# A change to a kernel

A Trainium2 kernel in raw Bass. Each change is traced through the code before it is run; then its result is given, and at the end why.

## The inputs

The reference program's inputs, by name, type and shape:

~~~text
x: float32 [3125, 256]
src: int32 [53125]
dst: int32 [53125]
edge_weight: float32 [53125]
L1_gnn_W_heads: float32 [8, 64, 256]
L1_gnn_b_heads: float32 [8, 64]
L1_gnn_a_heads: float32 [8, 128]
L1_gnn_g_heads: float32 [8, 64]
L1_gnn_beta_heads: float32 [8, 64]
L1_gnn_W_out: float32 [256, 512]
L1_gnn_b_out: float32 [256]
L1_gnn_a_out: float32 [512]
L1_gnn_g_out: float32 [256]
L1_gnn_beta_out: float32 [256]
~~~

## The kernel

This version passes the check below. Parts that the changes do not touch are left out, as marked.

~~~python
import concourse.bass as bass
from concourse import mybir
from contextlib import ExitStack
F32 = mybir.dt.float32
I32 = mybir.dt.int32
BF16 = mybir.dt.bfloat16
FP16 = mybir.dt.float16
U16 = mybir.dt.uint16
ALU = mybir.AluOpType
ACT = mybir.ActivationFunctionType
AX = mybir.AxisListType
P = 128
N = 3125
C = 256
HALF = C // 2
E = 53125
HEADS, D = 8, 64
HD = HEADS * D
T = -(-N // P)
LAST = N - (T - 1) * P
COLS = -(-E // P)
TAIL = E - (P - 1) * COLS
GP = 2
GROUPS = (E + T * (GP * P - 1)) // (GP * P)
CHUNKS = GROUPS * GP
QUAD = 4
QUADS = CHUNKS // QUAD
UNROLL = 4
SLOTS = UNROLL * QUAD
TILE_AT = 2
# ... lines 31 to 35 left out
PAD_CHUNKS = -(-COLS // P)
PITCH = CHUNKS + PAD_CHUNKS
REC = 4
BLOCK = 5
EPS = 1e-5
ALPHA = 0.2
assert CHUNKS % SLOTS == 0 and COLS % SLOTS == 0 and CHUNKS <= 512 and ROUNDS % 2 == 1 and RING * 4 == SLOTS
assert T % BLOCK == 0 and SORT_ROUNDS > 2 * (T // 2)
def build(nc, x, src, dst, edge_weight, W_heads, b_heads, a_heads, g_heads, beta_heads,
          W_out, b_out, a_out, g_out, beta_out, out):
    ctx = ExitStack()
    with ctx:
        def sb(name, shape, dt=F32):
            return ctx.enter_context(nc.sbuf_tensor(name, shape, dt))
        def sem(name):
            return ctx.enter_context(nc.semaphore(name))
        ctx.enter_context(nc.allow_non_contiguous_dma(reason="small weight vectors"))
        bank = [ctx.enter_context(nc.psum_tensor(f"bank{i}", [P, 512], F32)) for i in range(8)]
        table_a = nc.dram_tensor("table_a", (T * P, HALF), F32, kind="Internal").ap()
        table_b = nc.dram_tensor("table_b", (T * P, HALF), F32, kind="Internal").ap()
        records = nc.dram_tensor("records", (P * PITCH, REC), F32, kind="Internal").ap()
        table_1 = nc.dram_tensor("table_1", (T * P, W1), F32, kind="Internal").ap()
        table_2 = nc.dram_tensor("table_2", (T * P, W2), F32, kind="Internal").ap()
        iota_f = sb("iota_f", [P, 512])
        iota_lane = sb("iota_lane", [P, P], BF16)
        iota_chunk = sb("iota_chunk", [P, CHUNKS], FP16)
        row_i = sb("row_i", [P, 1], I32)
        row_f = sb("row_f", [P, 1])
        ident = sb("ident", [P, P])
        before = sb("before", [P, P])
# ... lines 66 to 76 stand in the diff
        final = carve(6 * HD, 4, C)
# ... lines 78 to 83 stand in the diff
        lo_i, tile_f, pos, pos_i = row_of(0).bitcast(I32), row_of(1), row_of(2), row_of(3).bitcast(I32)
        rank = row_of(4, 2 * COLS).rearrange("p (a c) -> p a c", a=2)
        w_b = row_of(6, COLS // 2).bitcast(BF16)
        s_odd = row_of(4, CHUNKS)
# ... lines 88 to 90 left out
        head_mean = scratch2[:, at:at + T * HEADS].rearrange("p (t h) -> p t h", h=HEADS)
        head_var = scratch2[:, at + T * HEADS:at + 2 * T * HEADS].rearrange("p (t h) -> p t h", h=HEADS)
        xs = sb("xs", [P, T, C])
        work = sb("work", [P, T, HD])
        stats = sb("stats", [P, T, 6])
        mv = sb("mv", [P, T, 2])
        rstd = sb("rstd", [P, T])
        nbias = sb("nbias", [P, T])
        norm = work[:, :, 0:C]
        acc = {"S": work[:, :, C:C + HALF + 1], "D": work[:, :, 0:HALF + 1]}
        s_src1 = sb("s_src1", [P, T, HEADS])
        s_src2 = sb("s_src2", [P, T, 1])
        given = sb("given", [P, 11, COLS])
# ... lines 104 to 108 left out
        count = sb("count", [P, T])
        cap_i = sb("cap_i", [P, T], I32)
        cap = sb("cap", [P, T])
        cap_sum = sb("cap_sum", [P, T])
# ... lines 113 to 119 stand in the diff
        oh_w = sort_ring[:, :, CHUNKS:CHUNKS + 3 * P].rearrange("p r (f c) -> p r f c", c=P)
        oh_i1 = sort_ring[:, :, CHUNKS + 3 * P:CHUNKS + 4 * P].bitcast(FP16)
        oh_i2 = sort_ring[:, :, CHUNKS + 4 * P:CHUNKS + 5 * P]
        oh_lane = sort_ring[:, :, CHUNKS + 5 * P:CHUNKS + 6 * P]
        by_dst = sb("by_dst", [P, CHUNKS, REC])
        s_lo = {"S": sb("s_lo_S", [P, CHUNKS]), "D": by_dst[:, :, 2]}
        s_idx = {"S": sb("s_idx_S", [P, CHUNKS], I32), "D": by_dst[:, :, 1].bitcast(I32)}
        s_w = {"S": sb("s_w_S", [P, CHUNKS]), "D": by_dst[:, :, 0]}
        rdeg = sb("rdeg", [P, T, 1])
        idx_now = sb("idx_now", [P, 2, SLOTS], I32)
        rec_now = sb("rec_now", [P, 2, SLOTS, REC])
# ... lines 131 to 133 left out
        rec = held[:, 0:REC * COLS].rearrange("p (c f) -> p c f", f=REC)
        rec_row = held[:, REC * COLS:(REC + 1) * COLS].bitcast(I32)
# ... lines 136 to 138 left out
        oh = sb("oh", [P, SLOTS, P])
        oh_flat = oh[:, :, :].rearrange("p a c -> p (a c)")
        wh = oh_flat[:, 0:4 * C].rearrange("p (k c) -> p k c", c=C)
        wo = oh_flat[:, 4 * C:4 * C + 2 * HD].rearrange("p (k c) -> p k c", c=HD)
        score = sb("score", [P, 2, QUAD * HEADS])
        lrelu = sb("lrelu", [P, 2, QUAD * HEADS])
        e_att = sb("e_att", [P, 2, QUAD * HEADS])
        gains = sort_ring[:, :, :].rearrange("p r c -> p (r c)")[:, 0:6 * (HD + C)].bitcast(F32)
        gh, betah = gains[:, 0:HD], gains[:, HD:2 * HD]
        go, betao = gains[:, 2 * HD:2 * HD + C], gains[:, 2 * HD + C:2 * (HD + C)]
        bias = {"1": gains[:, 2 * (HD + C):2 * (HD + C) + HD], "2": gains[:, 2 * (HD + C) + HD:3 * (HD + C)]}
        whT = sb("whT", [P, 2, HD])
        ah = sb("ah", [P, 4 * 2 * HEADS])
        ahT = sb("ahT", [P, 2, 2 * HEADS])
        bh_col = sb("bh_col", [P, 4])
        bah = sb("bah", [1, 2 * HEADS])
        woT = sb("woT", [P, 4, C])
        ao = sb("ao", [P, 4])
        aoT = sb("aoT", [P, 4, 2])
# ... lines 158 to 163 stand in the diff
        q_gains = sem("q_gains")
        iota_made = sem("iota_made")
        consts_made = sem("consts_made")
        dve_chain = sem("dve_chain")
        act_chain = sem("act_chain")
        pool_chain = sem("pool_chain")
# ... lines 170 to 175 stand in the diff
        rec_ready = sem("rec_ready")
        rec_staged = sem("rec_staged")
        scattered = [sem(f"scattered{i}") for i in range(2)]
# ... lines 179 to 185 left out
        moments_ready = sem("moments_ready")
# ... lines 187 to 190 left out
        tab_1 = [sem(f"tab_1{i}") for i in range(2)]
# ... lines 192 to 195 left out
        oh_ready = {o: sem(f"oh_ready_{o}") for o in "SD12"}
        sum_ready = {o: sem(f"sum_ready_{o}") for o in "12"}
        sum_free = {o: sem(f"sum_free_{o}") for o in "SD12"}
# ... lines 199 to 204 stand in the diff
        msg_ready = {o: sem(f"msg_ready_{o}") for o in "12"}
        featT_psum = {o: sem(f"featT_psum_{o}") for o in "12"}
        featT_ready = {o: sem(f"featT_ready_{o}") for o in "12"}
        dense_psum = {o: sem(f"dense_psum_{o}") for o in "12"}
# ... lines 209 to 220 left out
        def tile_numbers(engine, o, at, n):
            return nc.values_load_multi_w_load_instructions(
                group_tile[o][0:1, bass.ds(at, n)], engines=[engine], min_val=0, max_val=T - 1,
                skip_runtime_bounds_check_because="clamped to T - 1 when made")[1]
        block = ctx.enter_context(nc.Block())
# ... lines 226 to 240 stand in the diff
            for q in range(2):
                for s in range(2):
                    sp.dma_start(ah[D * q:D * q + D, q + HEADS * s:q + HEADS * s + 18 * 3 + 1:18],
                                 a_heads.rearrange("(k q) (s d) -> q s d k", q=2, s=2)[q, s]).then_inc(q_weights, 16)
            sp.dma_start(bh_col[:, :], b_heads.rearrange("(k q) d -> (q d) k", q=2)).then_inc(q_weights, 16)
            sp.dma_start(wo[:, :, :], W_out.rearrange("(k p) f -> p k f", p=P)).then_inc(q_weights, 16)
            sp.dma_start(ao[:, :], a_out.rearrange("(a p) -> p a", p=P)).then_inc(q_weights, 16)
            sp.dma_start(bo_col[:, :], b_out.rearrange("(k p) -> p k", p=P)).then_inc(q_weights, 16)
            sp.wait_ge(normed, T)
            for table, half in ((table_a, 0), (table_b, 1)):
                sp.dma_start(table.rearrange("(t p) c -> p t c", p=P),
                             work[:, :, half * HALF:(half + 1) * HALF]).then_inc(tab_ab, 16)
            for u in range(2):
                sp.wait_ge(scattered[u], 16 * SLOTS * (SORT_ROUNDS // 2))
            sp.dma_start(by_dst[:, :, :], records.rearrange("(p c) f -> p c f", p=P)[:, 0:CHUNKS, :]).then_inc(q_by_dst, 16)
            sp.wait_ge(edges_sorted, 1)
            sp.dma_start(bias["1"], b_heads.rearrange("h d -> (h d)").partition_broadcast(P)).then_inc(q_gains, 16)
            sp.dma_start(bias["2"], b_out.partition_broadcast(P)).then_inc(q_gains, 16)
            sp.dma_start(gh[:, :], g_heads.rearrange("h d -> (h d)").partition_broadcast(P)).then_inc(q_gains, 16)
            sp.dma_start(betah[:, :], beta_heads.rearrange("h d -> (h d)").partition_broadcast(P)).then_inc(q_gains, 16)
            sp.dma_start(go[:, :], g_out.partition_broadcast(P)).then_inc(q_gains, 16)
            sp.dma_start(betao[:, :], beta_out.partition_broadcast(P)).then_inc(q_gains, 16)
            for o, table, width, landed in (("1", table_1, W1, tab_1), ("2", table_2, W2, tab_2)):
                for t in range(T):
                    sp.wait_ge(dense_dve[o], t + 1)
                    sp.dma_start(table[t * P:(t + 1) * P, :], stage[:, t % 2, 0:width]).then_inc(landed[t % 2], 16)
            for t in range(T):
                n = P if t < T - 1 else LAST
                sp.wait_ge(final_ready, t + 1)
                sp.dma_start(out[t * P:t * P + n, :], final[0:n, t % 4, :]).then_inc(q_out[t % 4], 16)
            for k in range(4):
                sp.wait_ge(q_out[k], 16 * ((T + 3 - k) // 4))
        @block.gpsimd
# ... lines 274 to 279 stand in the diff
            def gather(table, to, u, b):
                nc.gpsimd.indirect_dma_start(
                    out=to, out_offset=None, in_=table[:, :],
                    in_offset=bass.IndirectOffsetOnAxis(ap=idx_now[:, u, b:b + 1], axis=0),
# ... lines 284 to 295 left out
            def gather_layer1(o, table, width):
# ... lines 297 to 299 left out
                round_indices(phase, "S", 0, phase % 2)
                for b in range(SLOTS):
                    gather(table, to(b), phase % 2, b)
                with pool.Fori(0, ROUNDS // 2) as i:
                    for u in range(2):
                        r, side = i * 2 + (u + 1), (phase + u + 1) % 2
                        round_indices(phase, "S", r, side)
# ... lines 307 to 310 left out
            pool.wait_ge(q_zero, 16)
            pool.wait_ge(rec_ready, 1)
            def scatter(r, u, first):
                if not first:
                    pool.wait_ge(scattered[u], r * (8 * SLOTS) - u * (8 * SLOTS))
                nc.gpsimd.tensor_copy(rec_now[:, u, :, :].rearrange("p c f -> p (c f)"),
                                      rec[:, bass.ds(r * SLOTS, SLOTS), :].rearrange("p c f -> p (c f)")).then_inc(rec_staged, 1)
                nc.gpsimd.tensor_copy(idx_now[:, u, :], rec_row[:, bass.ds(r * SLOTS, SLOTS)]).then_inc(rec_staged, 1)
# ... lines 319 to 336 left out
            def clear(o, t, width):
                pool.wait_ge(featT_psum[o], t + 1)
                nc.gpsimd.memset(work[:, t, 0:width], 0.0).then_inc(acc_cleared, 1)
            for t in range(T):
                clear("1", t, HD)
            pool.wait_ge(tab_1[0], 16 * ((T + 1) // 2))
            pool.wait_ge(tab_1[1], 16 * (T // 2))
            gather_layer1("1", table_1, W1)
            pool.wait_ge(q_gains, 16 * 6)
            for t in range(T):
                pool.wait_ge(head_sum, t + 1)
                y = work[:, t, :].rearrange("p (h d) -> p h d", h=HEADS)
                nc.gpsimd.tensor_tensor(y, y, head_mean[:, t, :].unsqueeze(2).to_broadcast([P, HEADS, D]), ALU.subtract).then_inc(centred, 1)
            def gain_offset(n, y, gain, offset):
# ... lines 351 to 353 left out
                nc.gpsimd.tensor_tensor(y, y, offset, ALU.add).then_inc(offset_added, 1)
# ... lines 355 to 363 left out
            for t in range(T):
                gain_offset(T + t, work[:, t, 0:C], go[:, :], betao[:, :])
        @block.scalar
        def _(act):
            def sort_fields(i):
                for k in range(SLOTS):
                    c, slot = i * SLOTS + k, k % RING
                    act.wait_ge(lane_ready, c + 1)
                    for to, by in ((oh_w[:, slot, 1, :], w_part[:, 1, bass.ds(c, 1)]), (oh_w[:, slot, 2, :], w_part[:, 2, bass.ds(c, 1)]),
                                   (oh_i2[:, slot, :], index[:, 1, bass.ds(c, 1)])):
                        last = nc.scalar.activation(to, oh_lane[:, slot, :], ACT.Copy, scale=by)
                    last.then_inc(fields_ready, 1)
            def normalise(t):
                nc.scalar.activation(norm[:, bass.ds(t, 1), :].rearrange("p t c -> p (t c)"), xs[:, bass.ds(t, 1), :].rearrange("p t c -> p (t c)"),
                                     ACT.Relu, bias=nbias[:, bass.ds(t, 1)], scale=rstd[:, bass.ds(t, 1)]).then_inc(normed, 1)
            with act.Fori(0, T // 2) as i:
                sort_fields(i)
            act.wait_ge(moments_ready, T)
            nc.scalar.activation(rstd[:, :], mv[:, :, 1], ACT.Sqrt, bias=eps[:, :]).then_inc(std_ready, 1)
# ... lines 383 to 390 left out
                sort_fields(i)
            def evacuate_features(o, t, nk):
                act.wait_ge(featT_psum[o], t + 1)
# ... lines 394 to 413 stand in the diff
                def weights(q, u):
                    act.wait_ge(lrelu_ready[o], q + 1)
                    nc.scalar.activation(e_att[:, u % 2, 0:QUAD * heads], lrelu[:, u % 2, 0:QUAD * heads], ACT.Exp,
                                         scale=-1.0).then_inc(e_ready[o], 1)
                def turn(i):
                    for u in range(UNROLL):
                        q = i * UNROLL + u
                        if not isinstance(i, int) or q + 2 < QUADS:
# ... lines 422 to 427 stand in the diff
                turn(0)
                with act.Fori(1, ROUNDS - 1) as i:
                    turn(i)
                turn(ROUNDS - 1)
            def elu_exponential(n, slot, y):
# ... lines 433 to 436 left out
                nc.scalar.activation(e, y, ACT.Relu, scale=-1.0).then_inc(act_chain, 1)
                act.wait_ge(act_chain, n + 1)
                nc.scalar.activation(e, e, ACT.Exp, scale=-1.0).then_inc(exp_ready, 1)
            attend("1")
            for t in range(T):
# ... lines 442 to 444 left out
                nc.scalar.activation(square[:, t % 4, :], work[:, t, :], ACT.Square).then_inc(squared, 1)
            act.wait_ge(square_used, T)
            nc.scalar.activation(head_var[:, :, :], head_var[:, :, :], ACT.Sqrt, bias=eps[:, :], scale=1.0 / D).then_inc(std_ready, 1)
            for t in range(T + 2):
                if t < T:
                    elu_exponential(t, t % 2, work[:, t, :])
                if t >= 2:
                    evacuate_features("2", t - 2, HD)
            attend("2")
            act.wait_ge(moments_ready, 3 * T)
            nc.scalar.activation(rstd[:, :], mv[:, :, 1], ACT.Sqrt, bias=eps[:, :]).then_inc(std_ready, 1)
            act.wait_ge(nb_ready, 2 + T // BLOCK)
            for t in range(T + 2):
                if t < T:
                    nc.scalar.activation(work[:, t, 0:C], work[:, t, 0:C], ACT.Identity, bias=nbias[:, t:t + 1],
                                         scale=rstd[:, t:t + 1]).then_inc(scaled, 1)
                if t >= 2:
# ... lines 462 to 468 stand in the diff
                    nc.tensor.transpose(bank[m][:, k * P:(k + 1) * P], wh[:, k, m * P:(m + 1) * P], ident[:, :])
            for k in range(2):
                for m in range(4):
                    b = bank[2 + m // 2][:, (m % 2) * C + k * P:(m % 2) * C + (k + 1) * P]
                    nc.tensor.transpose(b, wo[:, k, m * P:(m + 1) * P], ident[:, :])
            for m in range(2):
                for k in range(4):
                    nc.tensor.matmul(bank[4][:, m * 16:m * 16 + 16], wh[:, k, m * P:(m + 1) * P],
                                     ah[:, k * 16:(k + 1) * 16], start=(k == 0), stop=(k == 3))
            for m in range(4):
                for k in range(2):
                    nc.tensor.matmul(bank[4][:, 32 + 2 * m:34 + 2 * m], wo[:, k, m * P:(m + 1) * P],
                                     ao[:, k:k + 3:2], start=(k == 0), stop=(k == 1))
            for k in range(4):
                nc.tensor.matmul(bank[5][0:1, 0:16], bh_col[:, k:k + 1], ah[:, k * 16:(k + 1) * 16],
                                 start=(k == 0), stop=(k == 3))
            for k in range(2):
# ... lines 486 to 495 stand in the diff
                    last = nc.tensor.matmul(bank[b][:, 0:CHUNKS], lhs[b], oh_chunk[:, slot, :], start=start, stop=stop)
                last.then_inc(col_free, 1)
            def sort_round(i, at_start=False, at_end=False):
# ... lines 499 to 502 left out
            def sum_rows(o, phase, i, k):
# ... lines 504 to 507 left out
                pe.wait_ge(oh_ready[o], c + 1)
                pe.wait_ge(gathered[k], i * 16 + 16 * (phase * ROUNDS + 1))
                b = bank[4 + (k // GP) % 4]
# ... lines 511 to 517 stand in the diff
            with pe.Fori(1, SORT_ROUNDS - 1) as i:
                sort_round(i)
            sort_round(SORT_ROUNDS - 1, at_end=True)
            last = None
            for o, phase in (("S", 0), ("D", 1)):
# ... lines 523 to 525 left out
            def dense(o, nk, width, rhs, rhs_s, b_s, ns, feats_ready, feat):
                for t in range(T + 1):
                    if t < T:
                        feats_ready(t)
                        if t >= 2:
                            pe.wait_ge(featT_ready[o], t - 1)
                        for k in range(nk):
                            last = nc.tensor.transpose(bank[t % 2][:, k * P:(k + 1) * P], feat[:, t, k * P:(k + 1) * P], ident[:, :])
                        last.then_inc(featT_psum[o], 1)
                    if t >= 1:
                        u = t - 1
                        pe.wait_ge(featT_ready[o], u + 1)
                        if u >= 2:
                            pe.wait_ge(dense_dve[o], u - 1)
                        for k in range(nk):
                            nc.tensor.matmul(bank[2 + u % 2][:, 0:width], featT[:, u % 2, k * P:(k + 1) * P], rhs[:, k, :],
                                             start=(k == 0), stop=(k == nk - 1))
                        nc.tensor.matmul(bank[4 + u % 2][:, 0:ns], ones[0:1, 0:P], b_s[0:1, :], start=True, stop=False)
                        for k in range(nk):
                            last = nc.tensor.matmul(bank[4 + u % 2][:, 0:ns], featT[:, u % 2, k * P:(k + 1) * P], rhs_s[:, k, :],
                                                    start=False, stop=(k == nk - 1))
                        last.then_inc(dense_psum[o], 1)
            def attend(o):
                heads, width, s_src = (HEADS, HD, s_src1) if o == "1" else (1, C, s_src2)
                def transposed(q, u):
                    pe.wait_ge(oh_ready[o], q + 1)
                    for k in range(QUAD):
                        last = nc.tensor.transpose(bank[u % 2][:, k * P:(k + 1) * P], oh[:, u % UNROLL * QUAD + k, :], ident[:, :])
                    last.then_inc(ohT_psum[o], 1)
                def source_scores(q, u, tiles):
                    pe.wait_ge(ohT_ready[o], q + 1)
                    for k in range(QUAD):
                        last = nc.tensor.matmul(bank[2 + u % 2][:, k * heads:(k + 1) * heads], ohT[:, u % 2, k * P:(k + 1) * P],
                                                s_src[:, bass.ds(tiles[k // 2], 1), :].rearrange("p t h -> p (t h)"),
                                                start=True, stop=True)
                    last.then_inc(ssrc_ready[o], 1)
                def sums(q, u):
                    for k in range(QUAD):
                        if k % GP == 0:
                            pe.wait_ge(sum_free[o], q * 2 + (k // GP + 1))
                        pe.wait_ge(msg_ready[o], q * QUAD + (k + 1))
                        mm = nc.tensor.matmul(bank[4 + u % 2 * 2 + k // GP][:, 0:width], oh[:, u * QUAD + k, :],
                                              msg[:, u % 2 * QUAD + k, 0:width], start=(k % GP == 0), stop=(k % GP == GP - 1))
                        if k % GP == GP - 1:
                            mm.then_inc(sum_ready[o], 1)
                def turn(i):
                    n = 2 * UNROLL if not isinstance(i, int) or i < ROUNDS - 1 else 2 * UNROLL - 2
                    tiles = tile_numbers(mybir.EngineType.PE, "S", i * (2 * UNROLL) + (TILE_AT + 2), n)
                    for u in range(UNROLL):
                        q = i * UNROLL + u
                        if not isinstance(i, int) or q + 1 < QUADS:
                            source_scores(i * UNROLL + (u + 1), u + 1, tiles[2 * u:2 * u + 2])
                        sums(q, u)
                        if not isinstance(i, int) or q + 2 < QUADS:
                            transposed(i * UNROLL + (u + 2), u + 2)
                transposed(0, 0)
                transposed(1, 1)
                source_scores(0, 0, tile_numbers(mybir.EngineType.PE, "S", TILE_AT, 2))
# ... lines 584 to 587 left out
            dense("1", 2, HD, whT, ahT, bah, 2 * HEADS, lambda t: pe.wait_ge(normed, T + t + 1), norm)
            pe.wait_ge(dense_dve["1"], T)
            attend("1")
            dense("2", 4, C, woT, aoT, bao, 2, lambda t: pe.wait_ge(z_done, t + 1), work)
# ... lines 592 to 594 left out
        def _(dve):
            v = nc.vector
            linked = [0]
            def link(ins):
                linked[0] += 1
                ins.then_inc(dve_chain, 1)
                dve.wait_ge(dve_chain, linked[0])
            v.memset(nat["src"][:, :], T * P).then_inc(q_pad, 1)
# ... lines 603 to 610 stand in the diff
            for o in "SD":
                v.memset(group_tile[o][0:1, 0:TILE_AT], 0)
# ... lines 613 to 618 stand in the diff
            link(v.tensor_scalar(before[:, :], iota_f[:, 0:P], row_f[:, :], None, ALU.is_gt))
            dve.sem_inc(consts_made, 1)
            dve.sem_inc(chunks_summed, SLOTS)
            dve.sem_inc(col_free, RING)
            for o in "SD":
                dve.sem_inc(sum_free[o], 4)
            def tile_statistics(t):
                v.bn_stats(stats[:, bass.ds(t, 1), :].rearrange("p t c -> p (t c)"),
                           xs[:, bass.ds(t, 1), :].rearrange("p t c -> p (t c)")).then_inc(stats_ready, 1)
            def tile_moments(t, before):
                dve.wait_ge(stats_ready, t + (before + 1))
                v.bn_aggr(mv[:, t, :], stats[:, t, :]).then_inc(moments_ready, 1)
            def scales(n, a, b):
                dve.wait_ge(std_ready, n + 1)
                link(v.reciprocal(rstd[:, a:b], rstd[:, a:b]))
                v.scalar_tensor_tensor(out=nbias[:, a:b], in0=mv[:, a:b, 0], scalar=-1.0, in1=rstd[:, a:b],
                                       op0=ALU.mult, op1=ALU.mult).then_inc(nb_ready, 1)
            def positions(o, n, key):
# ... lines 637 to 640 left out
                for t in range(T):
                    last = v.tensor_scalar(in_tile[:, t, :], tile_f[:, :], float(t), 0.0, ALU.is_equal, ALU.add,
                                           accum_out=count[:, t:t + 1])
                last.then_inc(counted, 1)
                dve.wait_ge(offsets, n + 1)
                link(v.tensor_scalar(cap[:, :], bank[7][:, 0:T], float(GP * P - 1), None, ALU.add))
                link(v.tensor_copy(cap_i[:, :], cap[:, :]))
                link(v.tensor_scalar(cap_i[:, :], cap_i[:, :], 8, None, ALU.logical_shift_right))
                link(v.tensor_copy(cap[:, :], cap_i[:, :]))
                link(v.tensor_tensor_scan(cap_sum[:, :], ones[:, 0:T], cap[:, :], 0.0, ALU.mult, ALU.add))
# ... lines 651 to 661 stand in the diff
                    last = v.copy_predicated(pos[:, :], in_tile[:, t, :].bitcast(U16), rank[:, t % 2, :])
                link(last)
                link(v.tensor_scalar(pos[:, :], pos[:, :], -1.0, None, ALU.add))
                link(v.tensor_copy(pos_i[:, :], pos[:, :]))
                link(v.tensor_scalar(lo_i[:, :], pos_i[:, :], P - 1, None, ALU.bitwise_and))
# ... lines 667 to 672 stand in the diff
                v.tensor_copy(rec[:, :, 2], key_lo)
                v.memset(rec[:, :, 3], 1.0)
                link(v.scalar_tensor_tensor(out=pos[:, :], in0=lane, scalar=float(PITCH), in1=chunk, op0=ALU.mult, op1=ALU.add))
                v.tensor_copy(rec_row, pos[:, :]).then_inc(rec_ready, 1)
            def fields_by_src():
# ... lines 678 to 687 left out
                link(v.scalar_tensor_tensor(out=index[:, 1, :], in0=index[:, 1, :], scalar=float(P), in1=key_lo,
                                            op0=ALU.mult, op1=ALU.add))
                link(v.tensor_scalar(index[:, 1, :], index[:, 1, :], 1.0, None, ALU.add))
            def sort_column(c, slot):
                dve.wait_ge(col_free, c + 1)
                at = lane[:, bass.ds(c, 1)]
                v.tensor_scalar(oh_lane[:, slot, :], iota_lane[:, :], at, None, ALU.is_equal).then_inc(lane_ready, 1)
                v.tensor_scalar(oh_chunk[:, slot, :], iota_chunk[:, :], chunk[:, bass.ds(c, 1)], None, ALU.is_equal)
                v.tensor_scalar(oh_w[:, slot, 0, :], iota_lane[:, :], at, w_part[:, 0, bass.ds(c, 1)], ALU.is_equal, ALU.mult)
                v.tensor_scalar(oh_i1[:, slot, :], iota_lane[:, :], at, index[:, 0, bass.ds(c, 1)], ALU.is_equal,
                                ALU.mult).then_inc(col_ready, 1)
            def edges_by_src():
                dve.wait_ge(col_free, RING + COLS)
                link(v.tensor_scalar(s_lo["S"][:, :], bank[4][:, 0:CHUNKS], -1.0, None, ALU.add))
                link(v.tensor_scalar(s_odd[:, :], s_lo["S"][:, :], float(P), None, ALU.is_ge))
                link(v.scalar_tensor_tensor(out=s_idx["S"][:, :], in0=bank[3][:, 0:CHUNKS], scalar=2.0, in1=s_odd[:, :],
                                            op0=ALU.mult, op1=ALU.add))
                v.scalar_tensor_tensor(out=s_lo["S"][:, :], in0=s_odd[:, :], scalar=-float(P), in1=s_lo["S"][:, :],
                                       op0=ALU.mult, op1=ALU.add)
                link(v.tensor_copy(s_w["S"][:, :], bank[0][:, 0:CHUNKS]))
                link(v.tensor_add(s_w["S"][:, :], s_w["S"][:, :], bank[1][:, 0:CHUNKS]))
                link(v.tensor_add(s_w["S"][:, :], s_w["S"][:, :], bank[2][:, 0:CHUNKS]))
                dve.sem_inc(edges_sorted, 1)
            def weighted_one_hot(o, phase, i, k):
# ... lines 712 to 714 left out
                v.tensor_scalar(oh[:, k, :], iota_f[:, 0:P], s_lo[o][:, bass.ds(c, 1)], s_w[o][:, bass.ds(c, 1)],
                                ALU.is_equal, ALU.mult).then_inc(oh_ready[o], 1)
# ... lines 717 to 720 left out
            def layer0(o, phase):
                def add(i, j, tile):
# ... lines 723 to 738 left out
                dve.wait_ge(sum_free[o], GROUPS + 4)
# ... lines 740 to 742 left out
            def add_means(o, half, a, b):
                mean = acc[o][:, a:b, 0:HALF]
                link(v.tensor_tensor(mean, mean, rdeg[:, a:b, :].to_broadcast([P, b - a, HALF]), ALU.mult))
                link(v.tensor_tensor(half[:, a:b, :], half[:, a:b, :], mean, ALU.add))
# ... lines 747 to 749 left out
            positions("S", 1, nat["src"])
            fields_by_src()
            dve.wait_ge(pe_chain, 1)
            for m in range(2):
                v.tensor_copy(whT[:, m, :], bank[m][:, :])
                v.tensor_copy(woT[:, 2 * m:2 * m + 2, :].rearrange("p k c -> p (k c)"), bank[2 + m][:, :])
            v.tensor_copy(ahT[:, :, :].rearrange("p k c -> p (k c)"), bank[4][:, 0:32])
            v.tensor_copy(aoT[:, :, :].rearrange("p k c -> p (k c)"), bank[4][:, 32:40])
            v.tensor_copy(bah[0:1, :], bank[5][0:1, 0:16])
            v.tensor_copy(bao[0:1, :], bank[5][0:1, 16:18]).then_inc(w_evac, 1)
# ... lines 760 to 768 left out
                tile_moments(t, 0)
            scales(0, 0, T)
            with dve.Fori(T // 2, SORT_ROUNDS) as i:
# ... lines 772 to 777 stand in the diff
            dve.wait_ge(q_by_dst, 16)
            link(v.tensor_tensor(s_lo["D"], s_lo["D"], by_dst[:, :, 3], ALU.add))
            link(v.tensor_scalar(s_lo["D"], s_lo["D"], -1.0, None, ALU.add))
            degrees("S")
            add_means("S", xs[:, :, 0:HALF], 0, T)
            layer0("D", 1)
            degrees("D")
            def dense(o, width, ns, s_src, landed, t):
                dve.wait_ge(dense_psum[o], t + 1)
                if t >= 2:
                    dve.wait_ge(landed[t % 2], 16 * (t // 2))
                v.tensor_tensor(stage[:, t % 2, 0:width], bank[2 + t % 2][:, 0:width], bias[o], ALU.add)
                v.tensor_copy(s_src[:, t, :], bank[4 + t % 2][:, 0:ns])
# ... lines 791 to 816 stand in the diff
                    for k in range(QUAD):
                        b = u % UNROLL * QUAD + k
                        dve.wait_ge(gathered[b], i * 16 + 16 * ((1 + int(o)) * ROUNDS + 1 + u // UNROLL))
                    v.tensor_tensor(score[:, u % 2, 0:n].rearrange("p (k h) -> p k h", h=heads),
                                    bank[2 + u % 2][:, 0:n].rearrange("p (k h) -> p k h", h=heads),
                                    row_slots(u % UNROLL * QUAD, QUAD)[:, :, width:width + heads], ALU.add).then_inc(z_ready[o], 1)
# ... lines 823 to 825 left out
                def messages(q, u):
                    dve.wait_ge(e_ready[o], q + 1)
                    for k in range(QUAD):
                        row = row_slots(u * QUAD + k, 1)[:, 0, 0:width]
                        e, m = e_att[:, u % 2, k * heads:(k + 1) * heads], msg[:, u % 2 * QUAD + k, 0:width]
                        if heads == 1:
                            ins = v.tensor_scalar(m, row, e, None, ALU.mult)
                        else:
                            ins = v.tensor_tensor(m.rearrange("p (h d) -> p h d", h=heads),
                                                  row.rearrange("p (h d) -> p h d", h=heads),
                                                  e.unsqueeze(2).to_broadcast([P, heads, D]), ALU.mult)
                        ins.then_inc(msg_ready[o], 1)
                def add_groups(q, u, tiles):
                    for j in range(2):
                        dve.wait_ge(sum_ready[o], q * 2 + (j + 1))
                        add_group(o, acc, tiles[j], q * 2 + j, bank[4 + u % 2 * 2 + j][:, 0:width], 4)
                def turn(i):
                    tiles = tile_numbers(mybir.EngineType.DVE, "S", i * (2 * UNROLL) + (TILE_AT - 2), 2 * UNROLL)
# ... lines 844 to 857 stand in the diff
                    turn(i)
                turn(ROUNDS - 1)
                add_groups(QUADS - 1, UNROLL - 1, tile_numbers(mybir.EngineType.DVE, "S", TILE_AT + GROUPS - 2, 2))
            dve.wait_ge(acc_cleared, T)
            attend("1")
            dve.wait_ge(sum_free["1"], GROUPS + 4)
            def per_head(a):
                return a.rearrange("p (h d) -> p h d", h=HEADS)
            LAG = 3
            for t in range(T + LAG):
                if t < T:
                    link(v.tensor_reduce(head_mean[:, t, :], per_head(work[:, t, :]), AX.X, ALU.add))
                    v.tensor_scalar(head_mean[:, t, :], head_mean[:, t, :], 1.0 / D, None, ALU.mult).then_inc(head_sum, 1)
                if t >= LAG:
                    s = t - LAG
                    dve.wait_ge(squared, s + 1)
                    v.tensor_reduce(head_var[:, s, :], per_head(square[:, s % 4, :]), AX.X, ALU.add).then_inc(square_used, 1)
            dve.wait_ge(std_ready, 2 + T // BLOCK)
            link(v.reciprocal(head_var[:, :, :], head_var[:, :, :]))
            def elu(n, slot, y):
                dve.wait_ge(exp_ready, n + 1)
                return v.scalar_tensor_tensor(out=y, in0=neg_exp[:, slot, 0:y.shape[-1]], scalar=-1.0, in1=y, op0=ALU.add, op1=ALU.max)
            for t in range(T + 2 * LAG):
                if t < T:
                    y = per_head(work[:, t, :])
                    v.tensor_tensor(y, y, head_var[:, t, :].unsqueeze(2).to_broadcast([P, HEADS, D]), ALU.mult).then_inc(scaled, 1)
                if LAG <= t < T + LAG:
                    elu(t - LAG, (t - LAG) % 2, work[:, t - LAG, :]).then_inc(z_done, 1)
# ... lines 886 to 889 left out
            dve.wait_ge(sum_free["2"], GROUPS + 4)
            for t in range(T):
                v.bn_stats(stats[:, t, :], work[:, t, 0:C]).then_inc(stats_ready, 1)
# ... lines 893 to 895 left out
            for t in range(T):
# ... lines 897 to 901 left out
                v.tensor_tensor(final[:, t % 4, :], y, xs[:, t, :], ALU.add).then_inc(final_ready, 1)
# ... lines 903 to 918 left out
~~~

## The check

Each version is built for the chip and then run in the instruction-level simulator with its race detector on. The run must end, and the outputs must be finite and agree with the reference within bounds. A version can fail by a data race, a semaphore race, a deadlock, NaN or inf, wrong values, a read of memory that it has not written, or a refusal by the build. The simulator fills memory that was never written with NaN and refuses most reads of bytes that still belong to an earlier tile. The race detector takes semaphore waits and drains, with what follows from them, as order. Queue order serves between TensorE's matmuls and transposes, except in the row-tile case below; on another engine it does not order a compute instruction's write after an earlier compute instruction's read, whatever the distance. It also counts as data races, when nothing orders them, two engines on one PSUM bank and 32-partition quadrant, reads included; two matmuls from different row tiles of one tiling mode into one bank and quadrant; and two Pool instructions in which different Q7 cores both read or both write the same 16 partitions, the cores being counted from each operand's start partition. A wait on an engine's compute instruction covers its earlier compute instructions. Most reads of SBUF or PSUM bytes last written under another tensor's name are refused, padding included.

## Change 1, to the kernel above

~~~diff
--- before.py
+++ after.py
@@ -66,11 +66,10 @@
         ones = sb("ones", [P, COLS])
         one_b = sb("one_b", [P, 1], BF16)
         eps = sb("eps", [P, 1])
-        scratch = sb("scratch", [P, (COLS + GROUPS) * T // 2])
+        scratch = sb("scratch", [P, 12 * HD])
         def carve(at, a, b):
             return scratch[:, at:at + a * b].rearrange("p (a b) -> p a b", a=a)
         in_tile = scratch[:, 0:T * COLS // 2].bitcast(BF16).rearrange("p (t c) -> p t c", t=T)
-        below = scratch[0:1, T * COLS // 2:(COLS + GROUPS) * T // 2].bitcast(BF16).rearrange("p (g t) -> p g t", t=T)
         msg = carve(0, 2 * QUAD, HD)
         square = carve(0, 4, HD)
         neg_exp = carve(4 * HD, 2, HD)
@@ -78,6 +77,7 @@
         oh_count = scratch[:, 0:SLOTS * P // 2].bitcast(BF16).rearrange("p (a c) -> p a c", c=P)
         ohT = carve(8 * HD, 2, QUAD * P)
         featT = carve(10 * HD, 2, HD)
+        off_by = carve(10 * HD, QUAD, P)
         scratch2 = sb("scratch2", [P, 7 * COLS])
         def row_of(n, width=COLS):
             return scratch2[:, n * COLS:n * COLS + width]
@@ -113,7 +113,8 @@
         first = sb("first", [P, T])
         chunk = given[:, 9, :]
         lane = given[:, 10, :]
-        tile_sum = sb("tile_sum", [1, GROUPS])
+        group_no = sb("group_no", [P, 2])
+        tile_of = sb("tile_of", [P, 2])
         group_tile = {o: sb(f"group_tile_{o}", [1, TILE_AT + GROUPS], I32) for o in "SD"}
         sort_ring = sb("sort_ring", [P, RING, CHUNKS + 6 * P], BF16)
         oh_chunk = sort_ring[:, :, 0:CHUNKS]
@@ -158,6 +159,7 @@
         bo_col = sb("bo_col", [P, 2])
         bao = sb("bao", [1, 2])
         q_pad = sem("q_pad")
+        pad_row = sem("pad_row")
         q_x = sem("q_x")
         q_edges = sem("q_edges")
         q_weights = sem("q_weights")
@@ -170,6 +172,8 @@
         pe_chain = sem("pe_chain")
         w_evac = sem("w_evac")
         counted = sem("counted")
+        tiles_found = sem("tiles_found")
+        tiles_in_row = sem("tiles_in_row")
         offsets = sem("offsets")
         q_zero = sem("q_zero")
         acc_zeroed = sem("acc_zeroed")
@@ -199,6 +203,7 @@
         ohT_psum = {o: sem(f"ohT_psum_{o}") for o in "12"}
         ohT_ready = {o: sem(f"ohT_ready_{o}") for o in "12"}
         ssrc_ready = {o: sem(f"ssrc_ready_{o}") for o in "12"}
+        off_made = {o: sem(f"off_made_{o}") for o in "12"}
         z_ready = {o: sem(f"z_ready_{o}") for o in "12"}
         lrelu_ready = {o: sem(f"lrelu_ready_{o}") for o in "12"}
         e_ready = {o: sem(f"e_ready_{o}") for o in "12"}
@@ -226,15 +231,16 @@
         WEIGHT_DMAS = 4 + 12
         @block.sync
         def _(sp):
-            sp.wait_ge(q_pad, 4)
-            sp.wait_ge(acc_zeroed, 1)
-            zeros = work[:, 0:8, C:C + PITCH * REC // 8]
-            sp.dma_start(records.rearrange("(p c) f -> p (c f)", p=P).rearrange("p (a b) -> p a b", a=8), zeros).then_inc(q_zero, 16)
+            sp.wait_ge(q_pad, 3)
             for k, d in (("src", src), ("dst", dst)):
                 sp.dma_start(nat[k][0:P - 1, :], d[0:(P - 1) * COLS].rearrange("(p c) -> p c", c=COLS)).then_inc(q_edges, 16)
                 sp.dma_start(nat[k][P - 1:P, 0:TAIL], d[(P - 1) * COLS:E][None, :]).then_inc(q_edges, 16)
             sp.dma_start(nat_w[0:P - 1, :], edge_weight[0:(P - 1) * COLS].rearrange("(p c) -> p c", c=COLS)).then_inc(q_edges, 16)
             sp.dma_start(nat_w[P - 1:P, 0:TAIL], edge_weight[(P - 1) * COLS:E][None, :]).then_inc(q_edges, 16)
+            zeros = work[:, 0:8, C:C + PITCH * REC // 8]
+            sp.wait_ge(acc_zeroed, 1)
+            sp.dma_start(records.rearrange("(p c) f -> p (c f)", p=P).rearrange("p (a b) -> p a b", a=8), zeros).then_inc(q_zero, 16)
+            sp.wait_ge(pad_row, 1)
             sp.dma_start(xs[:, 0:T - 1, :], x[0:(T - 1) * P, :].rearrange("(t p) c -> p t c", p=P)).then_inc(q_x, 16)
             sp.dma_start(xs[0:LAST, T - 1, :], x[(T - 1) * P:N, :]).then_inc(q_x, 16)
             sp.dma_start(wh[:, :, :], W_heads.rearrange("(k q) d f -> (q d) k f", q=2)).then_inc(q_weights, 16)
@@ -274,6 +280,8 @@
         def _(pool):
             nc.gpsimd.iota(iota_i[:, :], pattern=[[1, 512]], base=0, channel_multiplier=0).then_inc(iota_made, 1)
             nc.gpsimd.iota(row_i[:, :], pattern=[[0, 1]], base=0, channel_multiplier=1).then_inc(iota_made, 1)
+            nc.gpsimd.memset(xs[:, T - 1, :], 0.0).then_inc(pad_row, 1)
+            nc.gpsimd.memset(work[:, :, C:HD], 0.0).then_inc(acc_zeroed, 1)
             def round_indices(phase, order, r, u):
                 nc.gpsimd.tensor_copy(idx_now[:, u, :], s_idx[order][:, bass.ds(r * SLOTS, SLOTS)]).then_inc(idx_ready, 1)
                 pool.wait_ge(idx_ready, r + (phase * ROUNDS + 1))
@@ -394,20 +402,27 @@
                 if t >= 2:
                     act.wait_ge(dense_psum[o], t - 1)
                 nc.scalar.copy(featT[:, t % 2, 0:nk], bank[t % 2][:, 0:nk]).then_inc(featT_ready[o], 1)
-            for b in range(T // BLOCK + 2):
-                if b < T // BLOCK:
-                    act.wait_ge(moments_ready, T + (b + 1) * BLOCK)
-                    nc.scalar.activation(rstd[:, b * BLOCK:(b + 1) * BLOCK], mv[:, b * BLOCK:(b + 1) * BLOCK, 1], ACT.Sqrt,
+            for b in range(1, T // BLOCK + 2):
+                if b <= T // BLOCK:
+                    act.wait_ge(moments_ready, T + b * BLOCK)
+                    nc.scalar.activation(rstd[:, (b - 1) * BLOCK:b * BLOCK], mv[:, (b - 1) * BLOCK:b * BLOCK, 1], ACT.Sqrt,
                                          bias=eps[:, :]).then_inc(std_ready, 1)
-                if 1 <= b <= T // BLOCK:
                     act.wait_ge(nb_ready, 1 + b)
-                    for t in range((b - 1) * BLOCK, b * BLOCK):
+                for t in range((b - 1) * BLOCK, b * BLOCK):
+                    if b <= T // BLOCK:
                         normalise(t)
-                if b >= 2:
-                    for t in range((b - 2) * BLOCK, (b - 1) * BLOCK):
-                        evacuate_features("1", t, C)
+                    if b >= 2:
+                        evacuate_features("1", t - BLOCK, C)
             def attend(o):
                 heads = HEADS if o == "1" else 1
+                def one_hots(q, u):
+                    for k in range(QUAD):
+                        last = nc.scalar.activation(off_by[:, k, :], iota_f[:, 0:P], ACT.Abs, scale=-1.0,
+                                                    bias=s_lo["S"][:, bass.ds(q * QUAD + k, 1)])
+                    last.then_inc(off_made[o], 1)
+                    act.wait_ge(off_made[o], q + 1)
+                    nc.scalar.activation(oh[:, u % UNROLL * QUAD:(u % UNROLL + 1) * QUAD, :], off_by[:, :, :], ACT.Relu,
+                                         scale=-1.0, bias=ones[:, 0:1]).then_inc(oh_ready[o], 1)
                 def transposed(q, u):
                     act.wait_ge(ohT_psum[o], q + 1)
                     nc.scalar.activation(ohT[:, u % 2, :], bank[u % 2][:, :], ACT.Copy).then_inc(ohT_ready[o], 1)
@@ -422,6 +437,12 @@
                             transposed(i * UNROLL + (u + 2), u)
                         if not isinstance(i, int) or q + 1 < QUADS:
                             weights(i * UNROLL + (u + 1), u + 1)
+                        if not isinstance(i, int) or q + 3 < QUADS:
+                            if not isinstance(i, int) or q >= 1:
+                                act.wait_ge(sum_ready[o], i * (2 * UNROLL) + 2 * u)
+                            one_hots(i * UNROLL + (u + 3), u + 3)
+                for q in range(3):
+                    one_hots(q, q)
                 transposed(0, 0)
                 transposed(1, 1)
                 weights(0, 0)
@@ -462,7 +483,17 @@
                     elu_exponential(T + t - 2, (T + t) % 2, work[:, t - 2, 0:C])
         @block.tensor
         def _(pe):
+            def prefix(n):
+                pe.wait_ge(counted, n + 1)
+                nc.tensor.matmul(bank[6][:, 0:T], before[:, :], count[:, :], start=True, stop=True)
+                nc.tensor.matmul(bank[7][:, 0:T], ones[:, 0:P], count[:, :], start=True, stop=True).then_inc(offsets, 1)
+                pe.wait_ge(tiles_found, n + 1)
+                for j in range(2):
+                    last = nc.tensor.matmul(bank[7][0:1, (2 + j) * P:(3 + j) * P], tile_of[:, j:j + 1], ident[:, :],
+                                            start=True, stop=True)
+                last.then_inc(tiles_in_row, 1)
             pe.wait_ge(consts_made, 1)
+            prefix(0)
             pe.wait_ge(q_weights, 16 * 9)
             for k in range(4):
                 for m in range(2):
@@ -486,10 +517,6 @@
                 last = nc.tensor.matmul(bank[5][0:1, 16:18], bo_col[:, k:k + 1], ao[:, k:k + 3:2],
                                         start=(k == 0), stop=(k == 1))
             last.then_inc(pe_chain, 1)
-            def prefix(n):
-                pe.wait_ge(counted, n + 1)
-                nc.tensor.matmul(bank[6][:, 0:T], before[:, :], count[:, :], start=True, stop=True)
-                nc.tensor.matmul(bank[7][:, 0:T], ones[:, 0:P], count[:, :], start=True, stop=True).then_inc(offsets, 1)
             def sort_place(slot, start, stop):
                 lhs = [oh_w[:, slot, f, :] for f in range(3)] + [oh_i1[:, slot, :], oh_i2[:, slot, :]]
                 for b in range(5):
@@ -511,7 +538,6 @@
                 nc.tensor.matmul(b[:, 0:HALF], oh[:, k, :], rows0[:, k, :], start=(k % GP == 0), stop=False)
                 nc.tensor.matmul(b[:, HALF:HALF + 1], oh_count[:, k, :], one_b[:, :], start=False,
                                  stop=(k % GP == GP - 1)).then_inc(chunks_summed, 1)
-            prefix(0)
             prefix(1)
             pe.wait_ge(w_evac, 1)
             sort_round(0, at_start=True)
@@ -603,8 +629,6 @@
             v.memset(nat["dst"][:, :], T * P).then_inc(q_pad, 1)
             v.memset(nat_w[:, :], 0.0).then_inc(q_pad, 1)
             v.memset(ah[:, :], 0.0)
-            v.memset(work[:, :, C:HD], 0.0).then_inc(acc_zeroed, 1)
-            v.memset(xs[:, T - 1, :], 0.0).then_inc(q_pad, 1)
             v.memset(ones[:, :], 1.0)
             v.memset(eps[:, :], EPS)
             v.memset(one_b[:, :], 1.0)
@@ -613,6 +637,8 @@
             dve.wait_ge(iota_made, 2)
             link(v.tensor_copy(iota_f[:, :], iota_i[:, :]))
             link(v.tensor_copy(row_f[:, :], row_i[:, :]))
+            v.tensor_copy(group_no[:, 0:1], row_f[:, :])
+            v.tensor_scalar(group_no[:, 1:2], row_f[:, :], float(P), None, ALU.add)
             v.tensor_copy(iota_lane[:, :], iota_i[:, 0:P])
             v.tensor_copy(iota_chunk[:, :], iota_i[:, 0:CHUNKS])
             v.tensor_scalar(ident[:, :], iota_f[:, 0:P], row_f[:, :], None, ALU.is_equal)
@@ -651,11 +677,11 @@
                 link(v.tensor_sub(first[:, :], cap_sum[:, :], cap[:, :]))
                 link(v.scalar_tensor_tensor(out=first[:, :], in0=first[:, :], scalar=float(GP * P), in1=bank[6][:, 0:T],
                                             op0=ALU.mult, op1=ALU.add))
-                link(v.tensor_tensor(below[0:1, :, :], cap_sum[0:1, :].unsqueeze(1).to_broadcast([1, GROUPS, T]),
-                                     iota_f[0:1, 0:GROUPS].unsqueeze(2).to_broadcast([1, GROUPS, T]), ALU.is_le))
-                link(v.tensor_reduce(tile_sum[0:1, :], below[0:1, :, :], AX.X, ALU.add))
-                link(v.tensor_scalar(tile_sum[0:1, :], tile_sum[0:1, :], float(T - 1), None, ALU.min))
-                link(v.tensor_copy(group_tile[o][0:1, TILE_AT:], tile_sum[0:1, :]))
+                for j in range(2):
+                    last = v.tensor_scalar(pos[:, 0:T], cap_sum[:, :], group_no[:, j:j + 1], 0.0, ALU.is_le, ALU.add,
+                                           accum_out=tile_of[:, j:j + 1])
+                    link(last)
+                v.tensor_scalar(tile_of[:, :], tile_of[:, :], float(T - 1), None, ALU.min).then_inc(tiles_found, 1)
                 link(v.tensor_scalar(pos[:, :], iota_f[:, 0:COLS], float(P * CHUNKS + 1), None, ALU.add))
                 for t in range(T):
                     link(v.tensor_tensor_scan(rank[:, t % 2, :], ones[:, :], in_tile[:, t, :], first[:, t:t + 1], ALU.mult, ALU.add))
@@ -667,6 +693,8 @@
                 link(v.tensor_copy(lane[:, :], lo_i[:, :]))
                 link(v.tensor_scalar(lo_i[:, :], pos_i[:, :], 7, None, ALU.logical_shift_right))
                 link(v.tensor_copy(chunk[:, :], lo_i[:, :]))
+                dve.wait_ge(tiles_in_row, n + 1)
+                v.tensor_copy(group_tile[o][0:1, TILE_AT:], bank[7][0:1, 2 * P:2 * P + GROUPS])
             def records_by_dst():
                 v.tensor_copy(rec[:, :, 0], nat_w)
                 v.tensor_copy(rec[:, :, 1].bitcast(I32), nat["src"])
@@ -772,6 +800,7 @@
                 for k in range(SLOTS):
                     sort_column(i * SLOTS + k, k % RING)
             edges_by_src()
+            dve.wait_ge(acc_zeroed, 1)
             layer0("S", 0)
             dve.wait_ge(tab_ab, 32)
             link(v.memset(acc["D"], 0.0))
@@ -791,26 +820,22 @@
                 v.tensor_copy(stage[:, t % 2, width:width + ns], bank[4 + t % 2][:, ns:2 * ns]).then_inc(dense_dve[o], 1)
             dve.wait_ge(q_gains, 16 * 6)
             for b in range(T // BLOCK + 2):
+                if 1 <= b <= T // BLOCK:
+                    scales(b, (b - 1) * BLOCK, b * BLOCK)
                 if b < T // BLOCK:
                     add_means("D", xs[:, :, HALF:C], b * BLOCK, (b + 1) * BLOCK)
-                    for t in range(b * BLOCK, (b + 1) * BLOCK):
+                for t in range(b * BLOCK, (b + 1) * BLOCK):
+                    if b < T // BLOCK:
                         tile_statistics(t)
+                    if b >= 2:
+                        dense("1", HD, HEADS, s_src1, tab_1, t - 2 * BLOCK)
+                if b < T // BLOCK:
                     for t in range(b * BLOCK, (b + 1) * BLOCK):
                         tile_moments(t, T)
-                if 1 <= b <= T // BLOCK:
-                    scales(b, (b - 1) * BLOCK, b * BLOCK)
-                if b >= 2:
-                    for t in range((b - 2) * BLOCK, (b - 1) * BLOCK):
-                        dense("1", HD, HEADS, s_src1, tab_1, t)
             def attend(o):
                 heads, width = (HEADS, HD) if o == "1" else (1, C)
                 acc = work[:, :, 0:width]
                 dve.sem_inc(sum_free[o], 4)
-                def one_hots(q, u):
-                    for k in range(QUAD):
-                        last = v.tensor_scalar(oh[:, u % UNROLL * QUAD + k, :], iota_f[:, 0:P],
-                                               s_lo["S"][:, bass.ds(q * QUAD + k, 1)], None, ALU.is_equal)
-                    last.then_inc(oh_ready[o], 1)
                 def scores(i, q, u):
                     n = QUAD * heads
                     dve.wait_ge(ssrc_ready[o], q + 1)
@@ -844,14 +869,10 @@
                     for u in range(UNROLL):
                         q, static = i * UNROLL + u, isinstance(i, int)
                         messages(q, u)
-                        if not static or q + 2 < QUADS:
-                            one_hots(i * UNROLL + (u + 2), u + 2)
                         if not static or q + 1 < QUADS:
                             scores(i, i * UNROLL + (u + 1), u + 1)
                         if not static or q >= 1:
                             add_groups(i * UNROLL + (u - 1), u - 1, tiles[2 * u:2 * u + 2])
-                one_hots(0, 0)
-                one_hots(1, 1)
                 scores(0, 0, 0)
                 turn(0)
                 with dve.Fori(1, ROUNDS - 1) as i:
~~~

### Trace

**Step 1. The diff, hunk by hunk.**
- `scratch` shrinks to 12*HD columns and `below` goes.
- `off_by = carve(10 * HD, QUAD, P)` is added.
- `tile_sum` becomes `group_no` and `tile_of`.
- New semaphores: `pad_row`, `tiles_found`, `tiles_in_row`, `off_made`.
- SP: edge loads move ahead of the zero DMA, the wait becomes `q_pad` 3, and a wait on `pad_row` is added.
- Pool: memsets of `xs[:, T-1]` and `work[:, :, C:HD]`.
- ACT: the normalise/evacuate loop is interleaved, and `one_hots` moves here from DVE.
- PE: `prefix` gains two matmuls into bank 7, and `prefix(0)` moves ahead of the weights.
- DVE: memsets removed, group tiles counted by `accum_out`, a late copy from bank 7, a wait on `acc_zeroed`, a reordered dense loop, `one_hots` removed.

**Step 2. Sizes.** N=3125 gives T=25. COLS=416, GROUPS=59500//256=232, CHUNKS=464, QUADS=116. `scratch` has 6144 columns. `in_tile` needs 25*416/2=5200 and fits. `featT` covers 5120..6143, `ohT` 4096..5119, `off_by` 5120..5631. `msg` ends at 4096. So the printed views fit, and `off_by` lies exactly on slot 0 of `featT`.

**Step 3. Start of SP and Pool.** Three `q_pad` increments remain, on the `nat` and `nat_w` memsets, so 3 is met. `pad_row` and `acc_zeroed` each get one increment from a Pool memset into SBUF, which is legal. The x loads wait for `pad_row` and the zero DMA for `acc_zeroed`. Does DVE overwrite `work[:, :, C:]` while the zero DMA still reads it? Layer 0 sums need gathers, and Pool issues `pool.wait_ge(q_zero, 16)` before its record scatters, ahead of them. That closes it.

**Step 4. Group tiles.** For j=0 and 1, partition p counts the tiles with `cap_sum <= p + 128j`. `cap_sum` is equal on all partitions, because `ones` is the stationary operand of the bank 7 matmul. Each accumulator write is linked before the `min`, whose `tiles_found` increment gates PE. The matmul takes lhsT [128,1] and ident [128,128] and writes [1,128] at columns 256 and 384. The read of 256..487 covers 232 groups.

Could PE write bank 7 while DVE reads it? The `cap` read is linked before `tiles_found`. The final copy waits for `tiles_in_row`. `prefix(1)` waits for `counted` 2, a later DVE instruction that covers the copy. This holds.

**Step 5. PE order.** `prefix(0)` needs `counted` 1, which needs only edge data. Do the weights block anything? DVE waits for `pe_chain` after `positions("S")`, and `prefix(1)` comes after the weight matmuls on PE. But `positions("S")` needs `prefix(1)`, which needs only `q_weights` from SP, gated by `acc_zeroed` and `pad_row`. No cycle.

**Step 6. Dense interleave.** ACT turn b waits for `moments_ready` T+5b, supplied by DVE turn b-1. DVE `scales(b)` needs `std_ready` b+1, supplied at the start of ACT turn b.

At b=2, ACT normalises 5..9 and evacuates 0..4. Evacuating 4 waits for `dense_psum` 3, so PE u=2, which needs `dense_dve` 1, given by DVE turn 2. DVE tile 4 needs PE u=4, preceded by the transposes of tile 5, already normalised. At b=6 ACT evacuates 20..24 and DVE consumes 20..24. No cycle appears.

**Step 7. `off_by` against `featT`.** Is the last PE read of slot 0 finished when ACT starts `one_hots(0, 0)`? The last evacuation is t=24, into slot 0, after `act.wait_ge(dense_psum[o], t - 1)`, that is 23. PE then waits for `featT_ready` 25 and runs u=24 on `featT[:, u % 2, k * P:(k + 1) * P]`, columns 5120..5375.

ACT goes on to `attend("1")`, where `for q in range(3): one_hots(q, q)` comes before `transposed(0, 0)`. The first Abs writes `off_by[:, 0, :]`, columns 5120..5247. Its printed body has no wait before that write. `dense_psum` 25 is never waited for there. The omitted ACT lines 433 to 436 belong to `elu_exponential`. The PE read and the ACT write are therefore unordered on the same bytes. PE starts u=24 only once evacuation 24 is complete, which is the moment ACT becomes free for Abs. This is a data race.

**Step 8. `off_by` against itself.** The first trips by hand:
- `one_hots(0,0)`: four Abs write columns 5120..5631, `off_made` becomes 1, wait 1, then Relu reads all of `off_by` and increments `oh_ready`.
- `one_hots(1,1)`: Abs writes `off_by[:, 0, :]` at once.

Is there a wait on the Relu between them? `act.wait_ge(off_made[o], q + 1)` covers the Abs instructions of the same call, not the Relu that follows it. ACT never waits for `oh_ready` in the printed lines. Queue order on ACT does not order a write after an earlier read under this check. The write in call 1 is unordered with the Relu read in call 0, and likewise 1 against 2. The Trainium skill's PSUM page calls the ScalarE queue strict FIFO, but the check does not take that as order here and asks for a semaphore wait or a drain.

In a middle turn, q=5 makes quad 8 after `sum_ready` 10. That sum used quad 4, and the previous Relu was for quad 7. So that wait does not cover it. Other waits do: the ACT copy at q=5 of transposed quad 7 follows PE, which waited for `oh_ready` of 7. The unordered pair is in the prologue.

**Step 9. Reuse of `oh`.** `one_hots(q+3)` writes the slots of quad q-1. `sum_ready` at 2q means the sums of quads 0..q-1 are done; for q=1 that is 2. The transposes of that quad precede its sums on PE. The first writes to `oh` in `attend("1")` follow layer 0 D through `moments_ready`. Closed.

**Step 10. Values.** Relu(1 - |s_lo - j|) is exact for integer lanes. Padding far from the range gives 0, as `is_equal` did. Bias is a [P,1] SBUF operand, legal on ACT.

**Step 11. Weighing.** The earliest fault met should be step 7: `attend("1")` overwrites slot 0 of `featT` with no wait on the last dense matmul. Step 8 follows a few instructions later and is independent of timing. Both are unordered accesses to one memory. Nothing before them deadlocks or spoils values. The forecast is a reported data race on `scratch`.

Verdict before the run: it fails with a data race (chance of passing: 4 in 100).

### Result

The version failed with a data race.

~~~text
RaceCondition: Single-core race (core 0)
WRITE(ah) without proper synchronization with prior op WRITE(ah) which is DVE instruction #4, but this WRITE is only synchronized with DVE instructions through #3. The current op is SDMA packets on HWDGE queue of SP (qSPDynamicHW) engines 0,1,2,3,4,5,6,7,8,9,10,11,12,13,14,15 (#10 on engine 0).
Prior Instruction I-6836 : DVE Memset out=[dt.float32@ah_set:[[64, 128], [1, 64]]] mode=Const constant=0 
Current Instruction I-65 :  SP DMACopy out=[dt.float32@ah_set:[[64, 64], [18, 4], [1, 1]]] in=[dt.float32@in_L1_gnn_a_heads_set:[[1, 64], [256, 4], [1, 1]]] queue=qSPDynamicHW mode=Copy oob_is_err=True cce_op=AluOpType.bypass single_packet=False ant_dge_precooked=False  update:S[q_weights]+=16
~~~

## Trying a fix

The message names DVE instruction #4, `v.memset(ah[:, :], 0.0)`, against an SP copy from `a_heads` into `ah`. The copy is ordered only through DVE #3. In the listing #1 to #3 are the memsets of `nat["src"]`, `nat["dst"]` and `nat_w`, each adding 1 to `q_pad`; the `ah` memset adds nothing. Previously its completion was covered by the fourth increment, on the `xs` memset. The change moved that memset to Pool under `pad_row` and lowered SP's wait to 3, so zeros may land over weights. A repair can give the `ah` memset an increment and make SP wait for 4. The same kind of missing order, a write without a wait on an earlier access, stands in ACT's `attend` prologue: steps 7 and 8 found both pairs on `off_by`, so waits are added there too.

~~~diff
--- before.py
+++ after.py
@@ -232,5 +232,5 @@
         @block.sync
         def _(sp):
-            sp.wait_ge(q_pad, 3)
+            sp.wait_ge(q_pad, 4)
             for k, d in (("src", src), ("dst", dst)):
                 sp.dma_start(nat[k][0:P - 1, :], d[0:(P - 1) * COLS].rearrange("(p c) -> p c", c=COLS)).then_inc(q_edges, 16)
@@ -442,5 +442,8 @@
                                 act.wait_ge(sum_ready[o], i * (2 * UNROLL) + 2 * u)
                             one_hots(i * UNROLL + (u + 3), u + 3)
+                act.wait_ge(dense_psum[o], T)
                 for q in range(3):
+                    if q:
+                        act.wait_ge(oh_ready[o], q)
                     one_hots(q, q)
                 transposed(0, 0)
@@ -629,5 +632,5 @@
             v.memset(nat["dst"][:, :], T * P).then_inc(q_pad, 1)
             v.memset(nat_w[:, :], 0.0).then_inc(q_pad, 1)
-            v.memset(ah[:, :], 0.0)
+            v.memset(ah[:, :], 0.0).then_inc(q_pad, 1)
             v.memset(ones[:, :], 1.0)
             v.memset(eps[:, :], EPS)
~~~

Four `q_pad` increments now cover DVE #1 to #4 before any load. ACT waits for `dense_psum` 25, which the last dense matmul gives without needing `attend`, and for each prologue Relu before the next Abs. Later calls are ordered through `oh_ready`, PE and `ohT_psum`. No buffer grows and no wait cycle appears. The remaining risk is a hidden fault in left-out lines, such as an order that the moved DVE one-hots used to supply; a pass is more likely than not. Chance of passing: 77 in 100.

The patched version passed the check.

The run confirms that the reported fault is gone and that nothing behind it stops the check; the patched version was not run on a chip. The patch cures the fault. The patch's counted `ah` memset is one way, not the only one: moving the uncounted memset ahead of that of `nat_w` would let the wait for 3 cover it. As the patch's edits were run only together, the pass does not prove that the `off_by` waits were needed. The edge loads now also wait for the `ah` memset, which they do not touch; a wait for 4 just before the `a_heads` copies would keep 3 there.

## Why change 1 failed

The deciding rule is in the check's text: a wait on an engine's compute instruction covers its earlier compute instructions, not later ones. Before the change, SP's wait for `q_pad` 4 reached past the uncounted memset because the last counted one stood behind it in DVE's order. `acc_zeroed`, which also stood on a later DVE memset, moved to Pool too, so neither wait reaches it now.

On a chip a late memset would zero loaded weights. The Trainium skill's overview calls unsynchronised access to one memory a real hazard. Here the copies also follow a long Pool memset and several DMAs, so harm is unlikely in practice, but no semaphore forbids it; not run.

The trace in hindsight. The trace reached the outcome by a wrong cause: steps 7 and 8 decided it, and the message names `ah`, not `scratch`. Step 3 counted "Three `q_pad` increments remain" without asking which memset the dropped fourth had covered.

Step 11, "The earliest fault met should be step 7", is false: the `ah` copy comes first. Step 10, "Padding far from the range", is false: an empty slot gives 0 - 1 = -1, next to lane 0, and Relu(1 - 1) is still 0.

Steps 7 and 8 follow from the printed code, but the first run stopped earlier and does not show them. The patched version has neither: ACT waits for `dense_psum` T before the prologue and for `oh_ready` before its second and third calls. The Relu of quad 2 is covered through PE and `ohT_psum`, as step 8 found for the turns. Step 3's closure on `q_zero` rested partly on left-out Pool lines.

To carry over. When an increment is moved to another engine or a wait count is lowered, list the earlier instructions on the old engine that the old wait covered and the new one does not, and find what now orders each before the accesses behind that wait that conflict with it on the same bytes.
